# A change to a kernel

A Trainium2 kernel in raw Bass. Each change is traced through the code before it is run; then its result is given, and at the end why.

## The inputs

From the reference program:

~~~python
kernel_name = 'mk_perceiver_d4_seqx_r4_8c3366'
~~~

The reference program's inputs, by name, type and shape:

~~~text
x: float32 [1, 128, 256]
ctx_1024: float32 [1, 12544, 256]
L0_xattn_Wq: float32 [256, 256]
L0_xattn_bq: float32 [256]
L0_xattn_Wk: float32 [256, 256]
L0_xattn_bk: float32 [256]
L0_xattn_Wv: float32 [256, 256]
L0_xattn_bv: float32 [256]
L0_xattn_Wo: float32 [256, 256]
L0_xattn_bo: float32 [256]
L0_attn_gamma: float32 [256]
L0_attn_Wq: float32 [256, 1024]
L0_attn_Wkv: float32 [256, 128]
L0_attn_q_scale: float32 [64]
L0_attn_k_scale: float32 [64]
L0_attn_null_kv: float32 [2, 2, 64]
L0_attn_Wout: float32 [1024, 256]
L0_ffn_W_r: float32 [256, 256]
L0_ffn_W_k: float32 [256, 256]
L0_ffn_W_v: float32 [256, 256]
L0_ffn_mu_r: float32 [256]
L0_ffn_mu_k: float32 [256]
L1_xattn_wq: float32 [256, 256]
L1_xattn_bq: float32 [256]
L1_xattn_wk: float32 [256, 256]
L1_xattn_bk: float32 [256]
L1_xattn_wv: float32 [256, 256]
L1_xattn_bv: float32 [256]
L1_xattn_wo: float32 [256, 256]
L1_xattn_bo: float32 [256]
L1_attn_Wq: float32 [256, 256]
L1_attn_Wk: float32 [256, 256]
L1_attn_Wv: float32 [256, 512]
L1_attn_Wg: float32 [256, 512]
L1_attn_gk_w1: float32 [256, 16]
L1_attn_gk_w2: float32 [16, 256]
L1_attn_gk_b2: float32 [256]
L1_attn_g_norm_w: float32 [128]
L1_attn_Wo: float32 [512, 256]
L1_ffn_r1_w: float32 [128, 262]
L1_ffn_r1_b: float32 [128]
L1_ffn_r2_w: float32 [32, 128]
L1_ffn_w_up: float32 [32, 1024, 256]
L1_ffn_w_down: float32 [32, 256, 512]
L1_ffn_a_up: float32 [16, 256, 256]
L1_ffn_a_down: float32 [16, 256, 128]
L2_xattn_edge_index: int32 [2, 16]
L2_xattn_Wq: float32 [256, 256]
L2_xattn_bq: float32 [256]
L2_xattn_Wk: float32 [256, 256]
L2_xattn_bk: float32 [256]
L2_xattn_Wv: float32 [256, 256]
L2_xattn_bv: float32 [256]
L2_attn_Wqa: float32 [256, 64]
L2_attn_Wqb: float32 [64, 256]
L2_attn_Wkva: float32 [256, 32]
L2_attn_Wkvb: float32 [32, 128]
L2_attn_Wout: float32 [256, 256]
L2_attn_bout: float32 [256]
L2_ffn_w_fc: float32 [1024, 256]
L2_ffn_b_fc: float32 [1024]
L2_ffn_w_proj: float32 [256, 1024]
L2_ffn_b_proj: float32 [256]
L3_xattn_Wq: float32 [256, 1024]
L3_xattn_Wk: float32 [256, 1024]
L3_xattn_Wv: float32 [256, 1024]
L3_xattn_Wo: float32 [1024, 256]
L3_attn_W_Q: float32 [8, 256, 32]
L3_attn_W_K: float32 [8, 256, 32]
L3_attn_W_V: float32 [8, 256, 32]
L3_attn_W_G: float32 [256, 256]
L3_attn_W_O: float32 [256, 256]
L3_attn_gn_weight: float32 [256]
L3_attn_gn_bias: float32 [256]
L3_ffn_alpha: float32 []
L3_ffn_w_gate: float32 [256, 8]
L3_ffn_b_gate: float32 [8]
L3_ffn_W1m: float32 [256, 1024]
L3_ffn_b1m: float32 [1024]
L3_ffn_W2m: float32 [1024, 256]
L3_ffn_b2m: float32 [256]
L3_ffn_W1e: float32 [8, 256, 1024]
L3_ffn_b1e: float32 [8, 1024]
L3_ffn_W2e: float32 [8, 1024, 256]
L3_ffn_b2e: float32 [8, 256]
~~~

## The kernel

This version passes the check below. Parts that the changes do not touch are left out, as marked.

~~~python
from contextlib import ExitStack
import numpy as np
import concourse.bass as bass
from concourse import mybir
F32 = mybir.dt.float32
BF16 = mybir.dt.bfloat16
F16 = mybir.dt.float16
F32R = mybir.dt.float32r
I32 = mybir.dt.int32
U32 = mybir.dt.uint32
ALU = mybir.AluOpType
ACT = mybir.ActivationFunctionType
AX = mybir.AxisListType
P = 128
D = 256
DT = D // P
KEYS = 12544
CH = 896
BLK = CH // 2
TPC = CH // P
NCH = KEYS // CH
LN_EPS = 1e-5
P_SHIFT = float(8 * np.log(2))
FIRST, LAST = 0, 12
class Chain:
    def __init__(self, eng, sem):
        self.eng, self.sem, self.n = eng, sem, 0
    def __call__(self, ins):
        self.n += 1
        ins.then_inc(self.sem, 1)
        self.eng.wait_ge(self.sem, self.n)
class Core:
    def __init__(self, nc, ctx, dram, cols):
        self.nc, self.ctx, self.dram, self.cols = nc, ctx, dram, cols
        self.x = ctx.enter_context(nc.sbuf_tensor("rows", [P, D], F32))
        self.const = ctx.enter_context(nc.sbuf_tensor("consts", [P, cols["const"]["_"]], F32))
        self.psum = ctx.enter_context(nc.psum_tensor("psum", [P, 8, 512], F32))
        self.w = None
    def constant(self, name):
        a, b = self.cols["const"][name]
        return self.const[:, a:b]
    def weight(self, name):
        a, b = self.cols[self.layer][name]
        return self.w[:, a:b]
    def kxn(self, name, k=DT):
        return self.weight(name).rearrange("p (k n) -> p k n", k=k)
    def ident(self, n=P):
        return self.constant("ident")[0:n, 0:n]
class Scope:
    def __init__(self, core, name):
        self.nc, self.name, self.ctx, self.sems = core.nc, name, ExitStack(), []
    def __enter__(self):
        return self
    def __exit__(self, *e):
        self.ctx.__exit__(*e)
        if e[0] is None:
            self.nc.clear_and_free_semaphores(self.sems)
            self.nc.all_engine_barrier(sem_only=True)
    def sb(self, name, shape, dt=F32):
        return self.ctx.enter_context(self.nc.sbuf_tensor(f"{self.name}_{name}", shape, dt))
    def signals(self, names):
        made = [self.nc.alloc_semaphore(f"{self.name}_{n}") for n in names.split()]
        self.sems += made
        return made
class Norm:
    def __init__(self, core, scope, src=None, gamma=None, tag="ln"):
        self.nc, self.ident, self.gamma = core.nc, core.ident(), gamma
        self.src = core.x[:] if src is None else src
        self.stats = scope.sb(f"{tag}_stats", [P, 6])
        self.mv = scope.sb(f"{tag}_mv", [P, 2])
        self.std = scope.sb(f"{tag}_std", [P, 1])
        self.rstd = scope.sb(f"{tag}_rstd", [P, 1])
        self.xn = scope.sb(f"{tag}_xn", [P, D])
        self.xnT = scope.sb(f"{tag}_xnT", [P, DT, P])
        self.ps = core.psum[:, 7, 0:DT * P]
        self.var_ready, self.std_ready, self.xn_ready, self.xT_in_psum, self.xT_ready = scope.signals(
            f"{tag}_var_ready {tag}_std_ready {tag}_xn_ready {tag}_xT_in_psum {tag}_xT_ready")
# ... lines 78 to 92 left out
    def scalar(self, act):
        act.wait_ge(self.var_ready, 1)
        self.nc.scalar.activation(self.std[:], self.rstd[:], ACT.Sqrt).then_inc(self.std_ready, 1)
    def tensor(self, pe):
        pe.wait_ge(self.xn_ready, 1)
        for k in range(DT):
            last = self.nc.tensor.transpose(self.ps[:, k * P:(k + 1) * P], self.xn[:, k * P:(k + 1) * P],
                                            self.ident)
        last.then_inc(self.xT_in_psum, 1)
def cross_attention_plain(core, name, heads, groups, wq, wk, wv, wo, bq, bk, bv, bo, scale):
    nc = core.nc
    dh = D // heads
    per = max(1, heads // DT)
    hq = per * P
    units = 2 if heads == 16 else 1
    UW = heads * P // units
    VW = heads * (dh + 1)
    with Scope(core, name) as s:
# ... lines 111 to 131 left out
        m3_dram = nc.dram_tensor(f"{name}_m3", [3 * heads, P], BF16).ap()
# ... lines 133 to 139 left out
        K_RING, S_RING, ST_RING, V_RING, O_RING, CTX_RING = 2, 2, 2, 2, 2, 2
        S_CREDIT = heads + 1
        ST_CREDIT = TPC * units + 1
        PV_CREDIT = TPC * units + 1
# ... lines 144 to 146 left out
        def _(sp):
            for g in range(groups):
                for ps_no in range(2):
                    base = (2 * g + ps_no) * NCH
                    with sp.Fori(0, NCH // 2) as i:
                        for b in range(2):
                            sp.wait_ge(ctx_free, i * 2 + (base + b + 1))
                            sp.dma_start(ctxb[:, b], ctxT[:, :, bass.ds(i * (2 * CH) + b * CH, CH)]).then_inc(
                                ctx_in[b], 16)
        @block.gpsimd
        def _(pool):
            pool.sem_inc(ctx_free, CTX_RING)
            pool.sem_inc(k_ready, K_RING)
            pool.sem_inc(s_full, S_CREDIT)
            pool.sem_inc(s_free, S_RING)
            pool.sem_inc(st_full, ST_CREDIT)
            pool.sem_inc(p_ready, ST_RING)
            pool.sem_inc(pv_done, PV_CREDIT)
            pool.sem_inc(v_ready, V_RING)
            pool.sem_inc(o_added, O_RING)
        @block.scalar
        def _(act):
            norm.scalar(act)
            for g in range(groups):
                def keys(i, b, base, k_free_wait):
                    k_free_wait()
                    for hb in range(4):
                        half, blk = hb // 2, hb % 2
                        act.wait_ge(k_in_psum, i * 8 + (4 * (base + b) + hb + 1))
                        nc.scalar.activation(kT[:, b, half, blk * BLK:(blk + 1) * BLK], ps[:, 6 + hb % 2, 0:BLK],
                                             ACT.Identity, bias=bk(g, half)).then_inc(k_ready, 1)
# ... lines 178 to 187 left out
                with act.Fori(0, NCH // 2) as i:
                    for b in range(2):
# ... lines 190 to 192 left out
                        for t in range(TPC):
                            for u in range(units):
# ... lines 195 to 197 left out
                                slot = (b * TPC + t) % 2
                                bank = 2 * ((at if units == 1 else u) % 2)
                                src = ps[:, bank:bank + 2, :].rearrange("p a n -> p (a n)")[:, 0:UW]
                                nc.scalar.activation(prob[:, slot, u * UW:(u + 1) * UW], src,
                                                     ACT.Exp).then_inc(p_ready, 1)
        @block.vector
        def _(dve):
# ... lines 205 to 208 left out
            for g in range(groups):
# ... lines 210 to 215 left out
                for k in range(DT):
                    if heads == 1:
                        last = nc.vector.tensor_copy(qbd[:, k, 0, :], qT[:, k, :])
                    else:
                        mask = core.constant(f"head{dh}")
                        last = nc.vector.tensor_tensor(
# ... lines 222 to 257 left out
                            nc.vector.tensor_tensor(v[:, b, t, :, 0:dh], src,
                                                    bv(g).rearrange("p (h w) -> p h w", h=heads),
                                                    ALU.add).then_inc(v_ready, 1)
                        dve.wait_ge(pv_done, i * (2 * cu) + ((g * NCH + b + 1) * cu + PV_CREDIT))
                        if b:
                            dve.wait_ge(o_added, i * 2 + (g * NCH + 1 + O_RING))
                        nc.vector.tensor_tensor(oacc[:], oacc[:], ps[:, 4 + b, 0:VW], ALU.add).then_inc(
                            o_added, 1)
                        if b:
                            dve.wait_ge(o_added, i * 2 + (g * NCH + 2 + O_RING))
                oa = oacc[:].rearrange("p (h w) -> p h w", h=heads)
                chain(nc.vector.reciprocal(rden[:], oa[:, :, dh:dh + 1]))
                nc.vector.tensor_tensor(o[:].rearrange("p (h w) -> p h w", h=heads), oa[:, :, 0:dh],
                                        rden[:].to_broadcast([P, heads, dh]), ALU.mult).then_inc(o_ready, 1)
                dve.wait_ge(oT_in_psum, g + 1)
                nc.vector.tensor_copy(oT[:].rearrange("p k t -> p (k t)"), ps[:, 4, 0:D]).then_inc(oT_ready, 1)
                if wo is None:
                    chain(nc.vector.tensor_tensor(core.x[:], core.x[:], o[:], ALU.add))
                else:
                    dve.wait_ge(y_in_psum, g + 1)
                    chain(nc.vector.tensor_tensor(core.x[:], core.x[:], ps[:, 5, 0:D], ALU.add))
                    if bo is not None and g == 0:
                        chain(nc.vector.tensor_tensor(core.x[:], core.x[:], bo, ALU.add))
        @block.tensor
        def _(pe):
            norm.tensor(pe)
            for g in range(groups):
                pe.wait_ge(norm.xT_ready, 1)
                if g:
                    pe.wait_ge(oT_ready, g)
                for half in range(DT):
                    for k in range(DT):
                        last = nc.tensor.matmul(ps[:, 4, half * P:(half + 1) * P], wq(g, k, half),
                                                norm.xnT[:, k, :], start=(k == 0), stop=(k == DT - 1))
                last.then_inc(q_in_psum, 1)
                def keys(i, b, base):
                    pe.wait_ge(ctx_in[b], i * 16 + (base // 2 + 1) * 16)
                    for hb in range(4):
                        half, blk = hb // 2, hb % 2
                        pe.wait_ge(k_ready, i * 8 + (4 * (base + b) + hb + 1))
                        for k in range(DT):
                            last = nc.tensor.matmul(ps[:, 6 + hb % 2, 0:BLK], wk(g, k, half),
                                                    ctxb[:, b, k, blk * BLK:(blk + 1) * BLK],
                                                    start=(k == 0), stop=(k == DT - 1))
                        if hb < 3:
                            last.then_inc(k_in_psum, 1)
                    return last
                pe.wait_ge(q_ready, g + 1)
                base = 2 * g * NCH
                with pe.Fori(0, NCH // 2) as i:
                    for b in range(2):
                        keys(i, b, base).then_inc(k_in_psum, 1)
                        pe.wait_ge(k_ready, i * 8 + (4 * (base + b) + 4 + K_RING))
                        pe.sem_inc(ctx_free, 1)
                        for h in range(heads):
                            at = (g * NCH + b) * heads + h
                            bank = 2 * (at % 2)
                            pe.wait_ge(s_free, i * (2 * heads) + (at + 1))
                            for blk in range(2):
                                if heads == 1:
                                    for k in range(DT):
                                        last = nc.tensor.matmul(ps[:, bank + blk, 0:BLK], qbd[:, k, 0, :],
                                                                kT[:, b, k, blk * BLK:(blk + 1) * BLK],
                                                                start=(k == 0), stop=(k == DT - 1))
                                else:
                                    last = nc.tensor.matmul(ps[:, bank + blk, 0:BLK],
                                                            qbd[:, h // per, h % per, :],
                                                            kT[:, b, h // per, blk * BLK:(blk + 1) * BLK],
                                                            start=True, stop=True)
                            last.then_inc(s_full, 1)
                pe.wait_ge(neg_ready, g + 1)
                nc.tensor.transpose(ps[0:3 * heads, 5, 0:P], m3f[:], ident).then_inc(m3_in_psum, 1)
                pe.wait_ge(m3_rows, 16 * (g + 1))
                base = (2 * g + 1) * NCH
                cu = TPC * units
                def scores(i, b, t):
                    for u in range(units):
                        at = (g * NCH + b) * cu + t * units + u
                        pe.wait_ge(p_ready, i * (2 * cu) + (at + 1))
                        slot = 2 * ((at if units == 1 else u) % 2)
                        flat = ps[:, slot:slot + 2, :].rearrange("p a n -> p (a n)")
                        for c0 in range(0, UW, 512):
                            w = min(512, UW)
                            nc.tensor.matmul(flat[:, c0:c0 + w], ones3[:],
                                             m3row[:, u * UW + c0:u * UW + c0 + w], start=True, stop=False,
                                             skip_group_check=True)
                        keys_of = kT[:, b, :, t * P:(t + 1) * P]
                        for k in range(DT) if units == 1 else [u]:
                            for c0 in range(0, hq, 512):
                                w = min(512, hq)
                                at0 = c0 + (k * hq if units == 1 and heads > 1 else 0)
                                q = qbd[:, k].rearrange("p j q -> p (j q)")
                                last = nc.tensor.matmul(flat[:, at0:at0 + w], keys_of[:, k, :],
                                                        q[:, c0:c0 + w], start=False, stop=True,
                                                        skip_group_check=True)
                        last.then_inc(st_full, 1)
                def values(i, b, t):
                    slot = (b * TPC + t) % 2
                    for u in range(units):
                        at = (g * NCH + b) * cu + t * units + u
                        pe.wait_ge(p_ready, i * (2 * cu) + (at + 1 + ST_RING))
                        for h in range(u * heads // units, (u + 1) * heads // units):
                            last = nc.tensor.matmul(ps[:, 4 + b, h * (dh + 1):(h + 1) * (dh + 1)],
                                                    prob[:, slot, h * P:(h + 1) * P], v[:, b, t, h, :],
                                                    start=(t == 0 and h == 0), stop=(t == TPC - 1),
                                                    skip_group_check=True)
                        last.then_inc(pv_done, 1)
                with pe.Fori(0, NCH // 2) as i:
                    for b in range(2):
                        keys(i, b, base).then_inc(k_in_psum, 1)
                        pe.wait_ge(k_ready, i * 8 + (4 * (base + b) + 4 + K_RING))
                        for t in range(TPC):
                            at = (g * NCH + b) * TPC + t
                            pe.wait_ge(v_ready, i * (2 * TPC) + (at + 1))
                            for k in range(DT):
                                last = nc.tensor.matmul(ps[:, 6 + at % 2, 0:D],
                                                        ctxb[:, b, k, t * P:(t + 1) * P], wv(g, k),
                                                        start=(k == 0), stop=(k == DT - 1))
                            last.then_inc(v_in_psum, 1)
                        pe.wait_ge(v_ready, i * (2 * TPC) + ((g * NCH + b + 1) * TPC + V_RING))
                        pe.sem_inc(ctx_free, 1)
                        pe.wait_ge(o_added, i * 2 + (g * NCH + b + 1))
                        scores(i, b, 0)
                        for t in range(1, TPC):
                            scores(i, b, t)
                            values(i, b, t - 1)
                        values(i, b, TPC - 1)
                pe.wait_ge(o_ready, g + 1)
                for k in range(DT):
                    last = nc.tensor.transpose(ps[:, 4, k * P:(k + 1) * P], o[:, k * P:(k + 1) * P], ident)
                last.then_inc(oT_in_psum, 1)
                if wo is not None:
                    pe.wait_ge(oT_ready, g + 1)
                    for k in range(DT):
                        last = nc.tensor.matmul(ps[:, 5, 0:D], oT[:, k, :], wo(g, k), start=(k == 0),
                                                stop=(k == DT - 1))
                    last.then_inc(y_in_psum, 1)
def split(nc, out_hi, out_lo, src, chain):
    chain(nc.vector.tensor_copy(out_hi, src))
    return nc.vector.tensor_tensor(out_lo, src, out_hi.bitcast(F32), ALU.subtract)
def cross_attention(core, name, heads, groups, wq, wk, wv, wo, bq, bk, bv, bo, scale):
    nc = core.nc
    dh = D // heads
    per = heads // DT
    hq = per * P
    units = 2 if heads == 16 else 1
    UW = heads * P // units
    HW = 3 * dh + 1
    BW = per * HW
    CU = TPC * units
    with Scope(core, name) as s:
        norm = Norm(core, s)
        ctxb = s.sb("ctx", [P, 2, DT, CH])
        chi, clo = s.sb("chi", [P, DT, CH], F32R), s.sb("clo", [P, DT, CH], F32R)
        khi, klo = s.sb("khi", [P, 2, DT, CH], F32R), s.sb("klo", [P, 2, DT, CH], F32R)
        v = s.sb("v", [P, 2, TPC, heads, HW], BF16)
        vrest = s.sb("vrest", [P, 2, D])
        p32 = s.sb("p32", [P, 2, UW])
        phi, plo = s.sb("phi", [P, 2, heads * P], F16), s.sb("plo", [P, 2, heads * P], F16)
        wkh, wkl = s.sb("wkh", [P, DT, D], F32R), s.sb("wkl", [P, DT, D], F32R)
        wvh, wvl = s.sb("wvh", [P, DT, D], F32R), s.sb("wvl", [P, DT, D], F32R)
        qT = s.sb("qT", [P, DT, P])
        qh, ql = s.sb("qh", [P, DT, per * P], F32R), s.sb("ql", [P, DT, per * P], F32R)
        chunk_max = s.sb("chunk_max", [P, 2, heads])
        run_max = s.sb("run_max", [P, heads])
        neg = s.sb("neg", [P, 2, heads])
        m3b = s.sb("m3b", [P, 3, heads], BF16)
        m3f = s.sb("m3f", [P, 3 * heads])
        m3T = s.sb("m3T", [3 * heads, P], BF16)
        m3row = s.sb("m3row", [3, heads * P], BF16)
        ones3 = s.sb("ones3", [3, P], BF16)
        oacc = s.sb("oacc", [P, DT, BW])
        rden = s.sb("rden", [P, heads, 1])
        o = s.sb("o", [P, D])
        oT = s.sb("oT", [P, DT, P])
        ps = core.psum
        ident = core.ident()
        m3_dram = nc.dram_tensor(f"{name}_m3", [3 * heads, P], BF16).ap()
        (weights_split, hi_ready, lo_ready, k_in_psum, khi_ready, klo_ready, q_in_psum, q_ready, s_full,
         s_free, max_step, neg_ready, m3_in_psum, m3T_ready, m3_stored, m3_rows, v_in_psum, v1_ready,
         rest_ready, v2_ready, v_ready, st_full, p32_ready, phi_ready, plo_ready, pv_done, o_added, o_ready,
         oT_in_psum, oT_ready, y_in_psum, chain_sem) = s.signals(
            "weights_split hi_ready lo_ready k_in_psum khi_ready klo_ready q_in_psum q_ready s_full "
            "s_free max_step neg_ready m3_in_psum m3T_ready m3_stored m3_rows v_in_psum v1_ready "
            "rest_ready v2_ready v_ready st_full p32_ready phi_ready plo_ready pv_done o_added o_ready "
            "oT_in_psum oT_ready y_in_psum chain_sem")
        ctx_in = s.signals("ctx_in0 ctx_in1")
        RING, ONE = 2, 1
        S_CREDIT, U_CREDIT = heads + 1, CU + 1
        ctxT = core.dram["ctxT"].rearrange("(k p) n -> p k n", p=P)
        block = s.ctx.enter_context(nc.Block())
        @block.sync
        def _(sp):
            for g in range(groups):
                if g:
                    sp.wait_ge(lo_ready, g * NCH + RING)
                for ps_no in range(2):
                    base = (2 * g + ps_no) * NCH
                    with sp.Fori(0, NCH // 2) as i:
                        for b in range(2):
                            sp.wait_ge(hi_ready, i * 2 + (base + b + 1))
                            if ps_no:
                                sp.wait_ge(lo_ready, i * 2 + (g * NCH + b + 1))
                            sp.dma_start(ctxb[:, b], ctxT[:, :, bass.ds(i * (2 * CH) + b * CH, CH)]).then_inc(
                                ctx_in[b], 16)
            sp.wait_ge(lo_ready, groups * NCH - 1 + RING)
            sp.dma_start(ctxb[:, 0], ctxT[:, :, 0:CH]).then_inc(ctx_in[0], 16)
        @block.gpsimd
        def _(pool):
            for sem, n in ((hi_ready, RING), (lo_ready, RING), (k_in_psum, ONE), (khi_ready, RING),
                           (klo_ready, RING), (s_full, S_CREDIT), (s_free, RING), (v_in_psum, ONE),
                           (rest_ready, RING), (v_ready, RING), (st_full, U_CREDIT), (phi_ready, RING),
                           (plo_ready, RING), (pv_done, U_CREDIT), (o_added, ONE)):
                pool.sem_inc(sem, n)
            for g in range(groups):
                base = (2 * g + 1) * NCH
                with pool.Fori(0, NCH // 2) as i:
                    for b in range(2):
                        pool.wait_ge(hi_ready, i * 2 + (base + b + 1 + RING))
                        pool.wait_ge(v_in_psum, i * (2 * TPC) + ((g * NCH + b) * TPC + ONE))
                        nc.gpsimd.tensor_tensor(clo[:], ctxb[:, b], chi[:].bitcast(F32),
                                                ALU.subtract).then_inc(lo_ready, 1)
                        for t in range(TPC):
                            at = (g * NCH + b) * TPC + t
                            rest = vrest[:, at % 2].rearrange("p (h w) -> p h w", h=heads)
                            v2 = v[:, b, t, :, dh + 1:2 * dh + 1]
                            pool.wait_ge(rest_ready, i * (2 * TPC) + (at + 1 + RING))
                            nc.gpsimd.tensor_copy(v2, rest).then_inc(v2_ready, 1)
                            pool.wait_ge(v2_ready, i * (2 * TPC) + (at + 1))
                            nc.gpsimd.tensor_tensor(v[:, b, t, :, 2 * dh + 1:HW], rest, v2,
                                                    ALU.subtract).then_inc(v_ready, 1)
        @block.scalar
        def _(act):
            norm.scalar(act)
            def keys(i, b, base, g):
                for hb in range(4):
                    hf, blk = hb // 2, hb % 2
                    act.wait_ge(k_in_psum, i * 8 + (4 * (base + b) + hb + 1 + ONE))
                    nc.scalar.activation(khi[:, b, hf, blk * BLK:(blk + 1) * BLK], ps[:, 6 + hb % 2, 0:BLK],
                                         ACT.Identity, bias=bk(g, hf)).then_inc(khi_ready, 1)
            for g in range(groups):
                base = 2 * g * NCH
                with act.Fori(0, NCH // 2) as i:
                    for b in range(2):
                        act.wait_ge(s_full, i * (2 * heads) + ((g * NCH + b) * heads + 1))
                        keys(i, b, base, g)
                act.wait_ge(m3T_ready, g + 1)
                act.dma_start(m3_dram[:, :], m3T[:]).then_inc(m3_stored, 16)
                act.wait_ge(m3_stored, 16 * (g + 1))
                act.dma_start(m3row[:], m3_dram.rearrange("(k h) q -> k (h q)", k=3)).then_inc(m3_rows, 16)
                base = (2 * g + 1) * NCH
                with act.Fori(0, NCH // 2) as i:
                    for b in range(2):
                        act.wait_ge(st_full, i * (2 * CU) + ((g * NCH + b) * CU + 1))
                        keys(i, b, base, g)
                        act.wait_ge(pv_done, i * (2 * CU) + ((g * NCH + b) * CU + 1))
                        for t in range(TPC):
                            at = (g * NCH + b) * TPC + t
                            act.wait_ge(v_in_psum, i * (2 * TPC) + (at + 1 + ONE))
                            nc.scalar.activation(v[:, b, t, :, 0:dh],
                                                 ps[:, 6 + at % 2, 0:D].rearrange("p (h w) -> p h w", h=heads),
                                                 ACT.Copy).then_inc(v1_ready, 1)
                        for t in range(TPC):
                            for u in range(units):
                                at = (g * NCH + b) * CU + t * units + u
                                slot = at % 2
                                tile = (b * TPC + t) % 2
                                src = ps[:, 2 * slot:2 * slot + 2, :].rearrange("p a n -> p (a n)")[:, 0:UW]
                                act.wait_ge(st_full, i * (2 * CU) + (at + 1 + U_CREDIT))
                                act.wait_ge(plo_ready, i * (2 * CU) + (at + 1))
                                nc.scalar.activation(p32[:, slot], src, ACT.Exp).then_inc(p32_ready, 1)
                                act.wait_ge(pv_done, i * (2 * CU) + (at + 1 + U_CREDIT - 2 * units))
                                nc.scalar.activation(phi[:, tile, u * UW:(u + 1) * UW], src,
                                                     ACT.Exp).then_inc(phi_ready, 1)
        @block.vector
        def _(dve):
            chain = Chain(dve, chain_sem)
            chain(nc.vector.memset(ones3[:], 1.0))
            chain(nc.vector.memset(v[:, :, :, :, dh:dh + 1].rearrange("p a t h w -> p (a t h) w"), 1.0))
            norm.vector(dve, chain)
            def upper(i, wait, n0):
                b = n0 % 2
                dve.wait_ge(ctx_in[b], i * 16 + (n0 // 2 + 1) * 16)
                wait()
                nc.vector.tensor_copy(chi[:], ctxb[:, b]).then_inc(hi_ready, 1)
            upper(0, lambda: None, 0)
            for g in range(groups):
                for hi, lo, w in ((wkh, wkl, wk), (wvh, wvl, wv)):
                    for k in range(DT):
                        last = split(nc, hi[:, k], lo[:, k], w(g, k), chain)
                    if w is wk:
                        chain(last)
                last.then_inc(weights_split, 1)
                chain(nc.vector.memset(run_max[:], -3.0e38))
                dve.wait_ge(q_in_psum, g + 1)
                for k in range(DT):
                    last = nc.vector.tensor_scalar(qT[:, k, :], ps[:, 4, k * P:(k + 1) * P], bq(g, k), scale,
                                                   ALU.add, ALU.mult)
                chain(last)
                mask = core.constant(f"head{dh}")
                for k in range(DT):
                    wide = p32[:, 0, 0:hq].rearrange("p (j q) -> p j q", j=per)
                    chain(nc.vector.tensor_tensor(wide, qT[:, k, :].unsqueeze(1).to_broadcast([P, per, P]),
                                                  mask.unsqueeze(2).to_broadcast([P, per, P]), ALU.mult))
                    last = split(nc, qh[:, k], ql[:, k], p32[:, 0, 0:hq], chain)
                    if k == 0:
                        chain(last)
                last.then_inc(q_ready, 1)
                base = 2 * g * NCH
                with dve.Fori(0, NCH // 2) as i:
                    for b in range(2):
                        upper(i, lambda: dve.wait_ge(k_in_psum, i * 8 + (4 * (base + b + 1) + ONE)), base + b + 1)
                        for h in range(heads):
                            at = (g * NCH + b) * heads + h
                            dve.wait_ge(s_full, i * (2 * heads) + (at + 1 + S_CREDIT))
                            bank = 2 * (at % 2)
                            nc.vector.tensor_reduce(chunk_max[:, b, h:h + 1], ps[:, bank:bank + 2, 0:BLK],
                                                    AX.XY, ALU.max).then_inc(s_free, 1)
                        dve.wait_ge(s_free, i * (2 * heads) + ((g * NCH + b + 1) * heads + RING))
                        if b:
                            dve.wait_ge(max_step, i * 2 + (g * NCH + 1))
                        nc.vector.tensor_tensor(run_max[:], run_max[:], chunk_max[:, b], ALU.max).then_inc(
                            max_step, 1)
                        if b:
                            dve.wait_ge(max_step, i * 2 + (g * NCH + 2))
                chain(nc.vector.tensor_scalar(neg[:, 0], run_max[:], -1.0, P_SHIFT, ALU.mult, ALU.add))
                for k in range(3):
                    chain(nc.vector.tensor_copy(m3b[:, k], neg[:, k % 2]))
                    if k < 2:
                        chain(nc.vector.tensor_tensor(neg[:, (k + 1) % 2], neg[:, k % 2], m3b[:, k],
                                                      ALU.subtract))
                nc.vector.tensor_copy(m3f[:], m3b[:].rearrange("p a h -> p (a h)")).then_inc(neg_ready, 1)
                dve.wait_ge(m3_in_psum, g + 1)
                nc.vector.tensor_copy(m3T[:], ps[0:3 * heads, 5, 0:P]).then_inc(m3T_ready, 1)
                chain(nc.vector.memset(oacc[:], 0.0))
                base = (2 * g + 1) * NCH
                with dve.Fori(0, NCH // 2) as i:
                    for b in range(2):
                        for hb in range(4):
                            hf, cols = hb // 2, slice((hb % 2) * BLK, (hb % 2 + 1) * BLK)
                            dve.wait_ge(khi_ready, i * 8 + (4 * (base + b) + hb + 1 + RING))
                            nc.vector.scalar_tensor_tensor(klo[:, b, hf, cols], ps[:, 6 + hb % 2, 0:BLK], bk(g, hf),
                                                           khi[:, b, hf, cols].bitcast(F32), ALU.add,
                                                           ALU.subtract).then_inc(klo_ready, 1)
                        for t in range(TPC):
                            at = (g * NCH + b) * TPC + t
                            dve.wait_ge(v1_ready, i * (2 * TPC) + (at + 1))
                            dve.wait_ge(v_ready, i * (2 * TPC) + (at + 1))
                            nc.vector.tensor_tensor(
                                vrest[:, at % 2].rearrange("p (h w) -> p h w", h=heads),
                                ps[:, 6 + at % 2, 0:D].rearrange("p (h w) -> p h w", h=heads),
                                v[:, b, t, :, 0:dh], ALU.subtract).then_inc(rest_ready, 1)
                        def place_free():
                            dve.wait_ge(v_in_psum, i * (2 * TPC) + ((g * NCH + b + 1) * TPC + ONE))
                            dve.wait_ge(lo_ready, i * 2 + (g * NCH + b + 1 + RING))
                        upper(i, place_free, base + b + 1)
                        for t in range(TPC):
                            for u in range(units):
                                at = (g * NCH + b) * CU + t * units + u
                                tile = (b * TPC + t) % 2
                                cols = slice(u * UW, (u + 1) * UW)
                                dve.wait_ge(phi_ready, i * (2 * CU) + (at + 1 + RING))
                                nc.vector.tensor_tensor(plo[:, tile, cols], p32[:, at % 2], phi[:, tile, cols],
                                                        ALU.subtract).then_inc(plo_ready, 1)
                        dve.wait_ge(pv_done, i * (2 * CU) + ((g * NCH + b + 1) * CU + U_CREDIT))
                        if b:
                            dve.wait_ge(o_added, i * 2 + (g * NCH + 1 + ONE))
                        nc.vector.tensor_tensor(oacc[:], oacc[:], ps[:, 4:6, 0:BW], ALU.add).then_inc(o_added, 1)
                        if b:
                            dve.wait_ge(o_added, i * 2 + (g * NCH + 2 + ONE))
                oa = oacc[:].rearrange("p a (j w) -> p (a j) w", w=HW)
                o3 = o[:].rearrange("p (h w) -> p h w", h=heads)
                nc.vector.reciprocal(rden[:], oa[:, :, dh:dh + 1])
                chain(nc.vector.tensor_tensor(o3, oa[:, :, 0:dh], oa[:, :, dh + 1:2 * dh + 1], ALU.add))
                chain(nc.vector.tensor_tensor(o3, o3, oa[:, :, 2 * dh + 1:HW], ALU.add))
                last = nc.vector.tensor_tensor(o3, o3, rden[:].to_broadcast([P, heads, dh]), ALU.mult)
                if bv is not None:
                    chain(last)
                    last = nc.vector.tensor_tensor(o[:], o[:], bv(g), ALU.add)
                last.then_inc(o_ready, 1)
                dve.wait_ge(oT_in_psum, g + 1)
                nc.vector.tensor_copy(oT[:].rearrange("p k t -> p (k t)"), ps[:, 4, 0:D]).then_inc(oT_ready, 1)
                dve.wait_ge(y_in_psum, g + 1)
                chain(nc.vector.tensor_tensor(core.x[:], core.x[:], ps[:, 5, 0:D], ALU.add))
                if bo is not None and g == 0:
                    chain(nc.vector.tensor_tensor(core.x[:], core.x[:], bo, ALU.add))
        @block.tensor
        def _(pe):
            norm.tensor(pe)
            def products(out, pairs):
                for n, (lhsT, rhs) in enumerate(pairs):
                    last = nc.tensor.matmul(out, lhsT, rhs, start=(n == 0), stop=(n == len(pairs) - 1))
                return last
            def keys(i, b, base, full, g):
                for hb in range(4):
                    hf, cols = slice((hb // 2) * P, (hb // 2 + 1) * P), slice((hb % 2) * BLK, (hb % 2 + 1) * BLK)
                    pe.wait_ge(khi_ready, i * 8 + (4 * (base + b) + hb + 1))
                    if full:
                        pe.wait_ge(klo_ready, i * 8 + (4 * (g * NCH + b) + hb + 1))
                    pairs = []
                    for k in range(DT):
                        pairs.append((wkh[:, k, hf], chi[:, k, cols]))
                        if full:
                            pairs.append((wkl[:, k, hf], chi[:, k, cols]))
                            pairs.append((wkh[:, k, hf], clo[:, k, cols]))
                    products(ps[:, 6 + hb % 2, 0:BLK], pairs).then_inc(k_in_psum, 1)
            for g in range(groups):
                pe.wait_ge(norm.xT_ready, 1)
                if g:
                    pe.wait_ge(oT_ready, g)
                for hf in range(DT):
                    last = products(ps[:, 4, hf * P:(hf + 1) * P],
                                    [(wq(g, k, hf), norm.xnT[:, k, :]) for k in range(DT)])
                last.then_inc(q_in_psum, 1)
                pe.wait_ge(weights_split, g + 1)
                pe.wait_ge(q_ready, g + 1)
                base = 2 * g * NCH
                with pe.Fori(0, NCH // 2) as i:
                    for b in range(2):
                        pe.wait_ge(hi_ready, i * 2 + (base + b + 1 + RING))
                        keys(i, b, base, False, g)
                        pe.wait_ge(khi_ready, i * 8 + (4 * (base + b) + 4 + RING))
                        for h in range(heads):
                            at = (g * NCH + b) * heads + h
                            pe.wait_ge(s_free, i * (2 * heads) + (at + 1))
                            for blk in range(2):
                                last = nc.tensor.matmul(ps[:, 2 * (at % 2) + blk, 0:BLK],
                                                        qh[:, h // per, (h % per) * P:(h % per + 1) * P],
# ... lines 686 to 692 left out
                def scores(i, b, t):
                    for u in range(units):
# ... lines 695 to 702 left out
                        keys_of = slice(t * P, (t + 1) * P)
                        for k in range(DT) if units == 1 else [u]:
                            for kk, qq in ((khi, qh), (klo, qh), (khi, ql)):
                                for c0 in range(0, hq, 512):
                                    w = min(512, hq)
                                    at0 = c0 + (k * hq if units == 1 else 0)
                                    last = nc.tensor.matmul(flat[:, at0:at0 + w], kk[:, b, k, keys_of],
                                                            qq[:, k, c0:c0 + w], start=False, stop=True,
# ... lines 711 to 726 left out
                with pe.Fori(0, NCH // 2) as i:
                    for b in range(2):
                        pe.wait_ge(hi_ready, i * 2 + (base + b + 1 + RING))
                        pe.wait_ge(lo_ready, i * 2 + (g * NCH + b + 1 + RING))
                        keys(i, b, base, True, g)
# ... lines 732 to 754 left out
    def __init__(self, core, scope, heads, width, per_bank, scale, mask):
        self.nc, self.ps, self.ident = core.nc, core.psum, core.ident()
        self.heads, self.width, self.per_bank, self.scale, self.mask = heads, width, per_bank, scale, mask
        self.p = scope.sb("p", [P, heads, width])
        self.top = scope.sb("top", [P, heads])
        self.pT = scope.sb("pT", [P, heads, P])
        self.s_in_psum, self.shifted, self.exp_done, self.p_ready, self.pT_in_psum, self.pT_ready = scope.signals(
            "s_in_psum shifted exp_done p_ready pT_in_psum pT_ready")
    def bc(self, a, width):
        return a.unsqueeze(2).to_broadcast([P, self.heads, width])
# ... lines 765 to 787 left out
    def scalar(self, act):
        act.wait_ge(self.shifted, 1)
        flat = self.p[:].rearrange("p h c -> p (h c)")
        self.nc.scalar.activation(flat, flat, ACT.Exp).then_inc(self.exp_done, 1)
    def tensor(self, pe):
        pe.wait_ge(self.p_ready, 1)
        for h in range(self.heads):
            last = self.nc.tensor.transpose(self.ps[:, h // 4, (h % 4) * P:(h % 4 + 1) * P],
                                            self.p[:, h, 0:P], self.ident)
        last.then_inc(self.pT_in_psum, 1)
def transposed(nc, ps, bank, src, tiles, ident, signal):
    for k in range(tiles):
        last = nc.tensor.transpose(ps[:, bank + k // 4, (k % 4) * P:(k % 4 + 1) * P],
                                   src[:, k * P:(k + 1) * P], ident)
    last.then_inc(signal, 1)
def projected(nc, out, xT, w, tiles, signal, start=True):
    for k in range(tiles):
        last = nc.tensor.matmul(out, xT[:, k, :], w[:, k], start=(k == 0), stop=(k == tiles - 1))
    if signal is not None:
        last.then_inc(signal, 1)
def l0_attn(core):
    nc, ps, ident = core.nc, core.psum, core.ident()
    H, DH = 16, 64
    with Scope(core, "l0a") as s:
        outer = Norm(core, s)
        inner = Norm(core, s, outer.xn[:], core.weight("gamma"), "inner")
        order = [h for n in range(2) for h in range(n, H, 2)]
# ... lines 815 to 872 left out
        def _(act):
            outer.scalar(act)
            inner.scalar(act)
            act.wait_ge(squares, 1)
            nc.scalar.activation(rn[:], ss[:], ACT.Sqrt).then_inc(norms, 1)
            soft.scalar(act)
        @block.tensor
        def _(pe):
# ... lines 881 to 886 left out
            for n in range(2):
                projected(nc, ps[:, 1 + n, :], inner.xnT, wq[:, :, n * 512:(n + 1) * 512], DT,
                          q_in_psum if n else None)
            pe.wait_ge(qk_ready, 1)
            for t in range(8):
# ... lines 892 to 954 left out
        def _(act):
            norm.scalar(act)
            act.wait_ge(r_in_psum, 1)
            nc.scalar.activation(r[:], ps[:, 0, 0:D], ACT.Sigmoid).then_inc(r_ready, 1)
        @block.tensor
        def _(pe):
            norm.tensor(pe)
            pe.wait_ge(mixed, 1)
            projected(nc, ps[:, 0, 0:D], mix[:, 0], core.kxn("fr"), DT, r_in_psum)
            wk = core.kxn("fk")
            for half in range(DT):
                for k in range(DT):
                    last = nc.tensor.matmul(ps[:, 1, half * P:(half + 1) * P], wk[:, k, half * P:(half + 1) * P],
                                            mix[:, 1, k], start=(k == 0), stop=(k == DT - 1))
            last.then_inc(k_in_psum, 1)
            pe.wait_ge(k_ready, 1)
            projected(nc, ps[:, 2, 0:D], kact, core.kxn("fv"), DT, y_in_psum)
def l1_attn(core):
    nc, ps, ident = core.nc, core.psum, core.ident()
    H, DK, DV, C = 4, 64, 128, 64
# ... lines 975 to 1119 left out
def l0_xattn(core):
    cross_attention(core, "l0x", 16, 1, *cross_weights(core, 1), 0.25)
def l1_xattn(core):
    cross_attention(core, "l1x", 16, 1, *cross_weights(core, 1), 0.25)
def l2_xattn(core):
    cross_attention_plain(core, "l2x", 1, 1, *cross_weights(core, 1), 1.0 / 16.0)
def l3_xattn(core):
    cross_attention(core, "l3x", 4, 4, *cross_weights(core, 4), 0.125)
def cross_weights(core, groups):
    def columns(name):
        m = core.kxn(name)
        return lambda g, k, half=None: (m[:, k, g * D:(g + 1) * D] if half is None
                                        else m[:, k, g * D + half * P:g * D + (half + 1) * P])
    has = core.cols[core.layer]
    col = lambda name: (lambda g, k: core.weight(name)[:, k:k + 1]) if name in has else (
        lambda g, k: core.constant("zero")[:, 0:1])
    row = lambda name: (lambda g: core.weight(name)) if name in has else None
    wo = None
    if "xo" in has:
        rows = core.kxn("xo", DT * groups)
        wo = lambda g, k: rows[:, DT * g + k, :]
    return (columns("xq"), columns("xk"), columns("xv"), wo, col("xbq"), col("xbk"), row("xbv"),
            core.weight("xbo") if "xbo" in has else None)
def l1_ffn(core):
    nc, ps, ident = core.nc, core.psum, core.ident()
    E, G, CAP, SLOTS, INTER, AI = 32, 16, 5, 32, 512, 128
    PER = P // SLOTS
    GROUPS = E // PER
    RING = 6
    with Scope(core, "l1f") as s:
# ... lines 1150 to 1164 left out
        up = s.sb("up", [P, RING, DT, 2 * INTER])
# ... lines 1166 to 1187 left out
        def _(sp):
            for e in range(E):
                if e >= RING:
                    sp.wait_ge(up_used, e - RING + 1)
                sp.dma_start(up[:, e % RING], core.dram["w_up"][e]).then_inc(up_in[e % RING], 16)
                if e >= RING:
                    sp.wait_ge(down_used, e - RING + 1)
                sp.dma_start(down[:, e % RING], core.dram["w_down"][e]).then_inc(down_in[e % RING], 16)
        @block.gpsimd
        def _(pool):
            for n in range(G):
                if n >= 2:
                    pool.wait_ge(ay_in_psum, n - 1)
                pool.dma_start(aup[:, n % 2], core.dram["a_up"][n]).then_inc(a_in[n % 2], 16)
                pool.dma_start(adown[:, n % 2], core.dram["a_down"][n]).then_inc(a_in[n % 2], 16)
        @block.vector
        def _(dve):
# ... lines 1205 to 1393 left out
def rotary(nc, src, even, odd, cos, sin, tmp, chain):
    x1, x2 = src
    nc.vector.tensor_tensor(tmp[0], x1, cos, ALU.mult)
    nc.vector.tensor_tensor(tmp[1], x2, sin, ALU.mult)
    nc.vector.tensor_tensor(tmp[2], x1, sin, ALU.mult)
    chain(nc.vector.tensor_tensor(tmp[3], x2, cos, ALU.mult))
    nc.vector.tensor_tensor(even, tmp[0], tmp[1], ALU.subtract)
    return nc.vector.tensor_tensor(odd, tmp[2], tmp[3], ALU.add)
def l2_attn(core):
    nc, ps, ident = core.nc, core.psum, core.ident()
    H, KV, DH, QL, KL, PAD = 16, 4, 16, 64, 32, 32
# ... lines 1405 to 1450 left out
        def _(act):
            norm.scalar(act)
            soft.scalar(act)
# ... lines 1454 to 1489 left out
def quantised(nc, chain, src, out, blocks, top, inv, scaled):
    wide = [P, blocks, 32]
    top, inv = top[:, 0:blocks], inv[:, 0:blocks]
    chain(nc.vector.tensor_reduce(top, src, AX.X, ALU.max, apply_absolute_value=True))
    chain(nc.vector.tensor_scalar(top, top, 2.0 ** -120, None, ALU.max))
    chain(nc.vector.tensor_scalar(top.bitcast(I32), top.bitcast(I32), 0x7F800000, None, ALU.bitwise_and))
    chain(nc.vector.tensor_scalar(top, top, 0.125, None, ALU.mult))
    chain(nc.vector.reciprocal(inv, top))
    chain(nc.vector.tensor_tensor(scaled, src, inv.unsqueeze(2).to_broadcast(wide), ALU.mult))
    chain(nc.vector.tensor_scalar(scaled, scaled, 1.5 * 2.0 ** 23, None, ALU.add))
    chain(nc.vector.tensor_scalar(scaled, scaled, 1.5 * 2.0 ** 23, None, ALU.subtract))
    return nc.vector.tensor_tensor(out, scaled, top.unsqueeze(2).to_broadcast(wide), ALU.mult)
def l2_ffn(core):
    nc, ps = core.nc, core.psum
    F = 1024
    FT = F // P
    with Scope(core, "l2f") as s:
# ... lines 1507 to 1556 left out
        def _(act):
            norm.scalar(act)
            act.wait_ge(h_ready, 1)
            nc.scalar.activation(h[:], h[:], ACT.Gelu).then_inc(gelu_done, 1)
        @block.tensor
        def _(pe):
# ... lines 1563 to 1583 left out
            for n in range(2):
                projected(nc, ps[:, 5 + n, :], xqT, wfT[:, :, n * 512:(n + 1) * 512], DT, h_in_psum if n else None)
            pe.wait_ge(hq_ready, 1)
            for k in range(FT):
# ... lines 1588 to 1592 left out
def l3_attn(core):
    nc, ps, ident = core.nc, core.psum, core.ident()
    H, DH = 8, 32
    with Scope(core, "l3a") as s:
# ... lines 1597 to 1659 left out
        def _(act):
            norm.scalar(act)
            act.wait_ge(g_in_psum, 1)
            nc.scalar.activation(sig[:], ps[:, 3, 0:D], ACT.Sigmoid).then_inc(gate_ready, 1)
            nc.scalar.activation(gate[:], ps[:, 3, 0:D], ACT.Copy).then_inc(gate_ready, 1)
            act.wait_ge(var_ready, 1)
            nc.scalar.activation(std[:], var[:], ACT.Sqrt).then_inc(std_ready, 1)
        @block.tensor
        def _(pe):
            norm.tensor(pe)
            pe.wait_ge(norm.xT_ready, 1)
            for bank, name in enumerate(("rq", "rk", "rv")):
                projected(nc, ps[:, bank, 0:D], norm.xnT, core.kxn(name), DT, qkv_in_psum if bank == 2 else None)
            projected(nc, ps[:, 3, 0:D], norm.xnT, core.kxn("rg"), DT, g_in_psum)
            pe.wait_ge(rot_ready, 1)
# ... lines 1675 to 1694 left out
def l3_ffn(core):
    nc, ps = core.nc, core.psum
    E, F = 8, 1024
    FT = F // P
    W1, W2, B1, B2 = 0, DT * F, DT * F + FT * D, DT * F + FT * D + FT
    WIDE = B2 + D
# ... lines 1701 to 1717 left out
        def _(sp):
            sp.dma_start(w[:, 0], core.dram["mlps"][E]).then_inc(w_in[0], 16)
            sp.wait_ge(chosen, 1)
            first = sp.value_load(topi[0:1, 0:1], min_val=0, max_val=E - 1)
            sp.dma_start(w[:, 1], core.dram["mlps"][bass.ds(first, 1)].squeeze(0)).then_inc(w_in[1], 16)
            second = sp.value_load(topi[0:1, 1:2], min_val=0, max_val=E - 1)
            sp.wait_ge(y_added, 1)
            sp.dma_start(w[:, 0], core.dram["mlps"][bass.ds(second, 1)].squeeze(0)).then_inc(w_in[0], 16)
# ... lines 1726 to 1756 left out
        def _(act):
            norm.scalar(act)
            act.wait_ge(shifted, 1)
            nc.scalar.activation(g[:], g[:], ACT.Exp).then_inc(exp_done, 1)
            for n in range(3):
                for t in range(FT):
                    act.wait_ge(h_in_psum, n * FT + t + 1)
                    nc.scalar.activation(hT[:, n % 2, t], ps[:, 3 + t % 4, 0:P], ACT.Gelu_apprx_tanh,
                                         bias=w[:, n % 2, B1 + t:B1 + t + 1]).then_inc(h_ready, 1)
# ... lines 1766 to 1791 left out
LAYERS = [[l0_xattn, l0_attn, l0_ffn], [l1_xattn, l1_attn, l1_ffn], [l2_xattn, l2_attn, l2_ffn],
          [l3_xattn, l3_attn, l3_ffn]]
def program(nc, dram, cols, out):
    with ExitStack() as ctx:
        core = Core(nc, ctx, dram, cols)
        x_in = nc.alloc_semaphore("x_in")
        const_in = nc.alloc_semaphore("const_in")
        weights_in = nc.alloc_semaphore("weights_in")
        stored = nc.alloc_semaphore("stored")
        with nc.Block() as block:
            @block.sync
            def _(sp):
                sp.dma_start(core.x[:], dram["x"]).then_inc(x_in, 16)
                sp.dma_start(core.const[:], dram["const"]).then_inc(const_in, 16)
                sp.wait_ge(x_in, 16)
                sp.wait_ge(const_in, 16)
        for layer in range(4):
# ... lines 1809 to 1811 left out
            with nc.sbuf_tensor(f"weights{layer}", [P, cols[core.layer]["_"]], F32) as w:
# ... lines 1813 to 1815 left out
                    def _(sp):
                        sp.dma_start(w[:], dram[core.layer]).then_inc(weights_in, 16)
                        sp.wait_ge(weights_in, 16 * (1 + sum(FIRST < 3 * (n + 1) for n in range(layer))))
# ... lines 1819 to 1823 left out
            def _(sp):
                sp.dma_start(out, core.x[:]).then_inc(stored, 16)
                sp.wait_ge(stored, 16)
# ... lines 1827 to 1842 left out
    base = (np.arange(0, 32, 2, dtype=np.float32) + np.float32(0.4 * 32)) / np.float32(1.4 * 32)
# ... lines 1844 to 1852 left out
def _kxn(w):
    k = w.shape[0] // P
    return w.reshape(k, P, -1).transpose(1, 0, 2).reshape(P, -1)
def _col(b):
    return b.reshape(-1, P).T
def _row(b):
    return np.broadcast_to(b.reshape(1, -1), (P, b.size))
def _pad(a):
    return np.concatenate([a, np.zeros((P - a.shape[0], a.shape[1]), a.dtype)], 0)
def _null_values(null_v, heads):
    z = np.zeros((P, heads * null_v.shape[1]), null_v.dtype)
    for n, h in enumerate([h for m in range(2) for h in range(m, heads, 2)]):
        z[2 * n:2 * n + 2, h * null_v.shape[1]:(h + 1) * null_v.shape[1]] = null_v
    return z
# ... lines 1867 to 1911 left out
def _each(w):
    return np.stack([_kxn(m) for m in w])
def _big(a):
    mlp = lambda w1, w2, b1, b2: np.concatenate([_kxn(w1), _kxn(w2), _col(b1), _row(b2)], 1)
    mlps = [mlp(a["L3_ffn_W1e"][e], a["L3_ffn_W2e"][e], a["L3_ffn_b1e"][e], a["L3_ffn_b2e"][e]) for e in range(8)]
    mlps.append(mlp(a["L3_ffn_W1m"], a["L3_ffn_W2m"], a["L3_ffn_b1m"], a["L3_ffn_b2m"]))
    return {
        "w_up": _each(a["L1_ffn_w_up"].transpose(0, 2, 1)), "w_down": _each(a["L1_ffn_w_down"].transpose(0, 2, 1)),
        "a_up": _each(a["L1_ffn_a_up"].transpose(0, 2, 1)), "a_down": _each(a["L1_ffn_a_down"].transpose(0, 2, 1)),
        "mlps": np.stack(mlps),
    }
def kernel(**inputs):
# ... lines 1924 to 1941 left out
    dram = {n: nc.dram_tensor(n, v.shape, mybir.dt.from_np(v.dtype), kind="ExternalInput").ap()
            for n, v in arrays.items()}
    out = nc.dram_tensor("out_0_dram", (P, D), F32, kind="ExternalOutput").ap()
# ... lines 1945 to 1948 left out
~~~

## The check

Each version is built for the chip and then run in the instruction-level simulator with its race detector on. The run must end, and the outputs must be finite and agree with the reference within bounds. A version can fail by a data race, a semaphore race, a deadlock, NaN or inf, wrong values, a read of memory that it has not written, or a refusal by the build. The simulator fills memory that was never written with NaN and refuses most reads of bytes that still belong to an earlier tile.

## Change 1, to the kernel above

~~~diff
--- before.py
+++ after.py
@@ -455,9 +455,10 @@
                     base = (2 * g + ps_no) * NCH
                     with sp.Fori(0, NCH // 2) as i:
                         for b in range(2):
-                            sp.wait_ge(hi_ready, i * 2 + (base + b + 1))
                             if ps_no:
                                 sp.wait_ge(lo_ready, i * 2 + (g * NCH + b + 1))
+                            else:
+                                sp.wait_ge(hi_ready, i * 2 + (base + b + 1))
                             sp.dma_start(ctxb[:, b], ctxT[:, :, bass.ds(i * (2 * CH) + b * CH, CH)]).then_inc(
                                 ctx_in[b], 16)
             sp.wait_ge(lo_ready, groups * NCH - 1 + RING)
@@ -482,6 +483,7 @@
                             rest = vrest[:, at % 2].rearrange("p (h w) -> p h w", h=heads)
                             v2 = v[:, b, t, :, dh + 1:2 * dh + 1]
                             pool.wait_ge(rest_ready, i * (2 * TPC) + (at + 1 + RING))
+                            pool.nop()
                             nc.gpsimd.tensor_copy(v2, rest).then_inc(v2_ready, 1)
                             pool.wait_ge(v2_ready, i * (2 * TPC) + (at + 1))
                             nc.gpsimd.tensor_tensor(v[:, b, t, :, 2 * dh + 1:HW], rest, v2,
~~~

### Trace

1. The diff, in order.
   - Hunk 1, sync queue of `cross_attention`: in pass 1 (`ps_no` = 1) the `hi_ready` wait goes and only the `lo_ready` wait remains. Pass 0 keeps `hi_ready` alone. It touches `ctxb[:, b]`, `ctx_in[b]`, `hi_ready` and `lo_ready`.
   - Hunk 2, gpsimd queue: `pool.nop()` is put between the `rest_ready` wait and the `tensor_copy` into `v2`.

2. Who uses `ctxb[:, b]` in `cross_attention`. The sync DMA writes it. Vector reads it in `upper` (`tensor_copy(chi[:], ctxb[:, b]).then_inc(hi_ready, 1)`). Pool reads it in pass 1 (`tensor_tensor(clo[:], ctxb[:, b], ...)` incrementing `lo_ready`). NCH = 12544/896 = 14, groups = 1 for l0x, and both semaphores start with a credit of RING = 2.

3. Numbers of the removed wait, g = 0, pass 1, base = 14. It was `hi_ready >= i*2 + 15 + b`. Chunk 14 (slot 0) needed 15, so 13 copies (0 to 12) done. Chunk 15 (slot 1) needed 16, so copies through 13 done. Those were the last pass-0 readers of each slot.

4. Does the remaining wait cover the middle of pass 1? For j = 2 the wait is `lo_ready >= 3`, so one Pool subtraction is done. That subtraction followed `pool.wait_ge(hi_ready, base + b + 1 + RING)` = 17, which is 15 copies, chunk 14 included. Both readers of slot 0 are therefore finished. For j = 7 (i = 3, b = 1) the wait is 8: six subtractions, chunk 19 included, and its copy precedes it. For j = 13 the wait is 14: twelve subtractions, which covers chunk 25. From j = 2 onward the removed wait was implied.

5. And j = 0 and j = 1? The waits are `lo_ready >= 1` and `lo_ready >= 2`. `pool.sem_inc(lo_ready, 2)` at the start of the Pool block meets both before any chunk is read. The extra guard `if g: sp.wait_ge(lo_ready, ...)` is skipped for g = 0 and stands before pass 0 anyway. Nothing holds these two DMAs behind pass 0's readers.

6. State when sync reaches them. The last pass-0 DMA, chunk 13 into slot 1, waited `hi_ready >= 14`: copies 0 to 11 done. Sync then issues chunk 14 into slot 0 and chunk 15 into slot 1 at once. Copy 12 reads slot 0 and sits in `upper` after `k_in_psum` reaches 4*12 + 1 = 49, which needs chunk 11's key products. Copy 13 comes a chunk later still. So the chunk-14 write and the read of chunk 12 have no order. Could the vector wait supply one? `dve.wait_ge(ctx_in[0], 7*16)` orders the copy after a load, never the next load after the copy.

7. Two DMAs on one slot. Chunk 13 and chunk 15 both write `ctxb[:, 1]`, with only the issue of chunk 14 between them. The Trainium skill's DMA page states that two DMAs through the same engine are not ordered and that only a completion semaphore gives order; sync waits on no `ctx_in`. That is a write against a write, in flight together on every schedule. Both also add 16 to `ctx_in[1]`, while vector waits for 112 for copy 13, so increments of either load can fill that count. A semaphore race exists too, but each increment follows its load's data writes.

8. Does it hang? `ctx_in` still receives every increment, `hi_ready` advances with the copies and `lo_ready` with Pool, so no count is lost. Values: copies 12 and 13 may take chunks 0 and 1 of the keys. In pass 0 they only feed `run_max`, which shifts the exponent, so a comparison of outputs might not even notice.

9. Hunk 2. `rest_ready` is awaited before the nop, the copy stays behind that wait, and `.then_inc(v2_ready, 1)` is still on the copy, followed by `pool.wait_ge(v2_ready, ...)`. The nop carries no increment and touches no memory. The hazard of a trailing nop used as a completion signal does not arise, so this hunk only costs issue time.

10. The final reload of chunk 0 into `ctxb[:, 0]` waits `lo_ready >= 13 + 2` = 15: 13 subtractions, through chunk 26, the last user of slot 0. That place holds.

11. Weighing. The credits of `lo_ready` open the first two loads of pass 1 while pass 0's slots are loading or unread. The unordered accesses to `ctxb` (DMA against DMA, DMA against vector copy) arise on every schedule and come ahead of the mixed counts on `ctx_in`, since data lands before the increment. The forecast is a data race on `ctxb` at the turn from pass 0 to pass 1 in l0x, with the semaphore race as the runner-up.

Verdict before the run: it fails with a data race (chance of passing: 3 in 100).

### Result

The version failed with a data race.

~~~text
RaceCondition: Single-core race (core 0)
WRITE(l0x_ctx) without proper synchronization with prior op WRITE(l0x_ctx) that updates l0x_ctx_in0 to 112, but this WRITE only waited on l0x_ctx_in0 >= 96. Both are SDMA packets (numbered per (queue, engine) ring, over the whole run, in the order their producers registered them): prior is packets on HWDGE queue of SP (qSPDynamicHW) engines 0,1,2,3,4,5,6,7,8,9,10,11,12,13,14,15 (#15 on engine 0); current is packets on HWDGE queue of SP (qSPDynamicHW) engines 0,1,2,3,4,5,6,7,8,9,10,11,12,13,14,15 (#17 on engine 0): same ring (engine 0), but no packet from #15 up to (not including) #17 carries D [cut]
Prior Instruction I-102 :  SP DMACopy out=[dt.float32@l0x_ctx_set:[[3584, 128], [896, 2], [1, 896]], R64[SP_bcreg0_lo:SP_bcreg0_hi]] in=[dt.float32@ctxT_set:R[SP_tmp_100][[12544, 128], [1605632, 2], [1, 896]], R64[SP_bcreg0_lo:SP_bcreg0_hi]] queue=qSPDynamicHW mode=Copy oob_is_err=True cce_op=AluOpType.bypass single_packet=False ant_dge_precooked=True  update:S[l0x_ctx_in0]+=16
Current Instruction I-127 :  SP DMACopy out=[dt.float32@l0x_ctx_set:[[3584, 128], [896, 2], [1, 896]], R64[SP_bcreg0_lo:SP_bcreg0_hi]] in=[dt.float32@ctxT_set:R[SP_tmp_125][[12544, 128], [1605632, 2], [1, 896]], R64[SP_bcreg0_lo:SP_bcreg0_hi]] queue=qSPDynamicHW mode=Copy oob_is_err=True cce_op=AluOpType.bypass single_packet=False ant_dge_precooked=True  update:S[l0x_ctx_in0]+=16
~~~

## Trying a fix

Steps 5 and 6 found this: nothing holds chunk 14's load behind slot 0's last pass-0 use. I-102 is chunk 12's load (`ctx_in0` to 112 = 7*16); I-127 is chunk 14's, which knows only the 96 that copy 10 awaited. The message's remainder is cut.

~~~diff
--- before.py
+++ after.py
@@ -454,4 +454,6 @@
                 for ps_no in range(2):
                     base = (2 * g + ps_no) * NCH
+                    if ps_no:
+                        sp.wait_ge(hi_ready, base + RING)
                     with sp.Fori(0, NCH // 2) as i:
                         for b in range(2):
~~~

At g = 0 the new wait is `hi_ready` >= 14 + 2, so copies 0 to 13 precede both opening loads of pass 1; later loads stay behind `lo_ready`, which implies the copies. Copy 13 needs only chunk 13's load and chunk 12's keys, so no cycle forms. With four groups `base` carries the count. The remaining risk is the detector missing the path from copy through Pool, or the nop; both look small. Chance of passing: 93 in 100.

The patched version passed the check.

The pass bears out the repair, though it was not run on a chip. The patch cures the fault; one wait per pass 1 replaces the dropped one. It is one count stricter than needed for chunk 14: a wait for 15, as in the kernel before the change, lets that load overlap copy 13, and 16 does not. "Copy 13 needs only" is too narrow: queue order also puts it after chunk 11's score reductions, which need no later load. The nop was not tested alone.

## Why change 1 failed

The Trainium skill's page on DMA bandwidth and descriptors gives the rule: sharing an engine or queue does not make an earlier DMA's write land before a later DMA's; where the later one writes or reads the bytes that the earlier one writes, it needs a wait that implies the earlier one's completion. Before the change, the `hi_ready` wait stood in pass 1 too and, for the two opening loads of l0x, asked for 15 and 16, counts reached only by copies that had themselves waited for the earlier loads.

A chip can be harmed: late bytes of chunk 12 may overwrite chunk 14's in the slot that pass 1 reads for keys and values (not run).

The trace in hindsight. The forecast before the first run was right. Step 5 decided it, with the credit of `lo_ready` opening both first loads of pass 1; step 7 supplied the write against write. Step 7 worked it out for chunks 13 and 15 in slot 1, while the message names the twin pair in slot 0.

Step 7 overstates with "in flight together on every schedule": the code shows them unordered on every schedule, while overlap depends on timing. Step 8 weighed only pass 0's maxima and left out stale bytes in pass 1's slots.

The first result settles the DMA pair. The read of copy 12 and the mixed counts on `ctx_in` are not in the printed part of the message; the patched version has neither, since its wait for 16 puts copies 0 to 13, and the loads that they waited for, before both opening loads.

To carry over. When a wait on a ring is dropped because another seems to imply it, test the first RING trips after a phase change: if the remaining semaphore's starting credit, or counts made before the previous phase, already meet them, that wait does not hold the new loads behind the previous phase's loads and reads, and another wait must.
